# A change to a kernel

A Trainium2 kernel in raw Bass. Each change is traced through the code before it is run; then its result is given, and at the end why.

## The inputs

From the reference program:

~~~python
kernel_name = 'mk_adaln_ffn_d1_seqx_r4_6849df'
_drawn_inputs = setup_inputs
def setup_inputs(seed: int=0):
    np.random.seed(seed)
    _w = jnp.asarray
    def _rec_inputs():
        import jax
        import jax.numpy as jnp
        _rk = jax.random.key(seed)
        x = -7.109e-05 + 0.9999 * jax.random.normal(jax.random.fold_in(_rk, 1), (8, 256, 512), jnp.float32)
        _lenS = 256 - jax.random.randint(jax.random.fold_in(_rk, 7), (8,), 0, max(1, 256 // 4) + 1, jnp.int32)
        _lenS2 = 256 - jax.random.randint(jax.random.fold_in(_rk, 8), (8,), 0, max(1, 256 // 4) + 1, jnp.int32)
        itok_B_0_6 = jax.random.randint(jax.random.fold_in(_rk, 11), (8,), 0, 7, jnp.int32)
        return (x, itok_B_0_6)
    x, itok_B_0_6 = _rec_inputs()
    def _L0_cond_setup():
        import jax, jax.numpy as jnp
        import numpy as np
        B, T, D_IN, D_OUT = (16, 512, 512, 512)
        N_ADAPTERS, RANK = (8, 16)
        key = jax.random.key(seed)
        k_x, k_w, k_a, k_b, k_s, k_idx = jax.random.split(key, 6)
        x = jax.random.normal(k_x, (B, T, D_IN), dtype=jnp.float32)
        W = jax.random.normal(k_w, (D_OUT, D_IN), dtype=jnp.float32) * (1.0 / np.sqrt(D_IN))
        A = jax.random.normal(k_a, (N_ADAPTERS, RANK, D_IN), dtype=jnp.float32) * 0.02
        Bm = jax.random.normal(k_b, (N_ADAPTERS, D_OUT, RANK), dtype=jnp.float32) * 0.02
        scalings = jnp.ones((N_ADAPTERS,), dtype=jnp.float32)
        adapter_idx = jax.random.randint(k_idx, (B,), 0, N_ADAPTERS, dtype=jnp.int32)
        return {'x': x, 'W': W, 'A': A, 'Bm': Bm, 'scalings': scalings, 'adapter_idx': adapter_idx}
    _L0_cond_all = _L0_cond_setup()
    _L0_cond_in = {k: v for k, v in _L0_cond_all.items() if k in ('W', 'A', 'Bm', 'scalings')}
    del _L0_cond_all
    def _L0_ffn_setup():
        import jax, jax.numpy as jnp
        import numpy as np
        B, S, D = (4, 512, 512)
        E, K, M = (8, 2, 256)
        key = jax.random.key(seed)
        k0, k1, k2, k3, k4 = jax.random.split(key, 5)
        d_scale = D ** (-0.5)
        m_scale = M ** (-0.5)
        return {'x': jax.random.normal(k0, (B, S, D), jnp.float32), 'w_gate': jax.random.normal(k1, (D, E), jnp.float32) * d_scale, 'wi_0': jax.random.normal(k2, (E, D, M), jnp.float32) * d_scale, 'wi_1': jax.random.normal(k3, (E, D, M), jnp.float32) * d_scale, 'wo': jax.random.normal(k4, (E, M, D), jnp.float32) * m_scale}
    _L0_ffn_all = _L0_ffn_setup()
    _L0_ffn_in = {k: v for k, v in _L0_ffn_all.items() if k in ('w_gate', 'wi_0', 'wi_1', 'wo')}
    del _L0_ffn_all
    return {'x': x, 'itok_B_0_6': itok_B_0_6, 'L0_cond_W': _L0_cond_in['W'], 'L0_cond_A': _L0_cond_in['A'], 'L0_cond_Bm': _L0_cond_in['Bm'], 'L0_cond_scalings': _L0_cond_in['scalings'], 'L0_ffn_w_gate': _L0_ffn_in['w_gate'], 'L0_ffn_wi_0': _L0_ffn_in['wi_0'], 'L0_ffn_wi_1': _L0_ffn_in['wi_1'], 'L0_ffn_wo': _L0_ffn_in['wo']}
def setup_inputs(seed=0):
    import zlib
    import numpy as np
    out = dict(_drawn_inputs(seed))
    spreads = {'L0_cond_scalings': (1.0, 0.543)}
    factors = {}
    for name, (base, spread) in spreads.items():
        noise = np.random.default_rng([zlib.crc32(name.encode()), seed]).standard_normal(out[name].shape)
        drawn = base * np.exp(spread * noise) if base else spread * noise
        out[name] = jnp.asarray(drawn.astype(out[name].dtype))
    for name, factor in factors.items():
        out[name] = (out[name] * factor).astype(out[name].dtype)
    return out
~~~

## The kernel

This version passes the check below. Parts that the changes do not touch are left out, as marked.

~~~python
import numpy as np
import concourse.bass as bass
from concourse import mybir
from concourse.alu_op_type import AluOpType as ALU
F32, F32R = mybir.dt.float32, mybir.dt.float32r
BF16, I32, U32 = mybir.dt.bfloat16, mybir.dt.int32, mybir.dt.uint32
ACT = mybir.ActivationFunctionType
AX = mybir.AxisListType
P = 128
BATCHES, SEQ, D = 8, 256, 512
TOKENS = BATCHES * SEQ
KD = D // P
ADAPTERS, RANK = 8, 16
EXPERTS, TOP, M = 8, 2, 256
KM = M // P
GROUPS = 3
AROWS = GROUPS * 2 * RANK
ROWS = AROWS + 2 * EXPERTS
THIRD = 2 * RANK
PIECES = KD + KM
PAIRS = PIECES // 2
BLOCKS = TOKENS // P
ENTRIES = BLOCKS * TOP
TILES = TOP * TOKENS // P + EXPERTS - 1
VALUES = 5
Y_RING, Y_SLOTS = 3, 4
SCRATCH = 4096
WARM = 9
EARLY_TILES = YG_SLOTS = GROUP = 4
EARLY_PAIRS = 3 * PAIRS
LATE_PAIRS = {-1: (9,), 0: (10, 11), 1: (12, 13), 2: (14, 15), 3: (16, 17), 4: (18, 19), 5: (20,), 6: (21,), 7: (22,), 8: (23,)}
FIRST_TILE = [TILES - min(TILES, (min(EXPERTS - e, TOP) * TOKENS + (P - 1) * (EXPERTS - e)) // P) for e in range(EXPERTS)]
FIRST_TILE[EXPERTS - 1] = TILES - BLOCKS
FIRST_TILE[EXPERTS - 2] = TILES - 2 * BLOCKS
C_EXPERT = 0
C_THR = C_EXPERT + EXPERTS
C_TILE = C_THR + BLOCKS
C_BASE = C_TILE + 40
C_SUM = C_BASE + 40
C_BLOCK = C_SUM + BLOCKS * EXPERTS
C_ROW = C_BLOCK + ENTRIES
C_GATE = C_ROW + 1
C_ADAPTER = C_GATE + EXPERTS
C_SAME = C_ADAPTER + 1
C_IOTA = C_SAME + 2 * RANK
C_TILE2 = C_IOTA + 2 * P
C_UPPER = C_TILE2 + 2 * TILES
C_INDEX = C_UPPER + P
C_SCALING = C_INDEX + BATCHES
C_W_GATE = C_SCALING + ADAPTERS
C_EYE = C_W_GATE + KD * EXPERTS
C_ALL = C_EYE + EXPERTS
L_IDENT, L_PAD, L_ALL = 0, P, P + 40
def constants(adapter, scalings, w_gate):
# ... lines 55 to 62 left out
    c[AROWS:ROWS, C_GATE:C_GATE + EXPERTS] = np.tile(np.eye(EXPERTS), (2, 1))
# ... lines 64 to 76 left out
def build(nc, xT, x, wT, w, a_all, b_rows, b_all, experts, consts, late_consts, zeros, out):
    y_rows = nc.dram_tensor("y_rows", (TOKENS, D), F32).ap()
    start = nc.sbuf_base + (-nc.sbuf_base) % 64
    def size(shape, dt):
        n = {BF16: 2}.get(dt, 4)
        for s in shape[1:]:
            n *= s
        return n + (-n) % 32
    top = [start]
    def put(name, shape, dt, at=None):
        if at is None:
            at = top[0]
            top[0] += size(shape, dt)
        return nc.alloc_sbuf_tensor_at(name, shape, dt, offset=at)
# ... lines 91 to 100 left out
    top[0] = start + 3 * one_expert + BATCHES * 2 * KD * SEQ * 4
    xa_st = put("xa_st", [AROWS, BATCHES, SEQ], F32R)
    assert top[0] <= start + 6 * one_expert
    top[0] = start + 6 * one_expert
    w_nat = put("w_nat", [P, KD, D], F32, top[0])
# ... lines 106 to 108 left out
    b_nat = put("b_nat", [P, KD, ADAPTERS * RANK], F32)
    assert top[0] <= start + 7 * one_expert
    top[0] = start + 3 * one_expert
# ... lines 112 to 117 left out
    top[0] = start + 7 * one_expert
    wt_hi = put("wt_hi", [P, KD, D], F32R)
    wt_raw = put("wt_raw", [P, KD, D], F32, top[0])
    wt_lo = put("wt_lo", [P, KD, D], F32R)
    y_sb = put("y_sb", [P, Y_SLOTS, D], F32)
    g8 = put("g8", [EXPERTS, D + ADAPTERS * RANK], F32, top[0] - 2 * D * 4)
    assert top[0] <= end_weights
    top[0] = end_weights
    lconst = put("lconst", [P, L_ALL], F32)
    ident, pad_row = lconst[:, L_IDENT:L_IDENT + P], lconst[:, L_PAD:L_PAD + TILES]
# ... lines 128 to 135 left out
    yg = put("yg", [P, YG_SLOTS, D], F32)
    yt_hi = put("yt_hi", [P, 2, KD, P], F32R)
    yt_lo = put("yt_lo", [P, 2, KD, P], F32R)
    inter = put("inter", [P, M], F32)
# ... lines 140 to 143 left out
    top[0] = shared
# ... lines 145 to 176 left out
    place = put("place", [P, EXPERTS, BLOCKS], F32)
# ... lines 178 to 200 left out
    idx_f = put("idx_f", [P, TILES], F32, a_hl_at + 832)
    def const(c, n, rows=P):
        return sconst[0:rows, c:c + n]
    wg = const(C_W_GATE, KD * EXPERTS).rearrange("p (k e) -> p k e", k=KD)
    adapter_b = const(C_INDEX, BATCHES).bitcast(I32)
    scal_b = const(C_SCALING, ADAPTERS, AROWS)
    bank = [nc.alloc_psum_tensor(f"bank{i}", [P, 512], F32) for i in range(8)]
    ps_y = bank[0:Y_RING]
    ps_xa = [bank[3][0:ROWS, 0:SEQ], bank[4][0:ROWS, 0:SEQ]]
    ps_log = [bank[5 + i][:, 0:2 * EXPERTS].rearrange("p (j e) -> p j e", j=2) for i in range(2)]
    ps_g8 = [bank[7][0:EXPERTS], bank[6][0:EXPERTS, 256:256 + ADAPTERS * RANK]]
    ps_wg = bank[5][:, 64:64 + KD * EXPERTS]
    ps_g = bank[6][:, 64:64 + EXPERTS]
    ps_gate = bank[6][0:2 * RANK, 128:128 + BATCHES * EXPERTS]
# ... lines 215 to 218 left out
    ps_h, ps_o = [bank[3], bank[4]], [bank[5], bank[6]]
    ps_yt, ps_it = [bank[7], bank[2]], bank[1]
    S = nc.alloc_semaphore
# ... lines 222 to 228 left out
    y_stored = [S(f"y_stored{i}") for i in range(Y_SLOTS)]
# ... lines 230 to 232 left out
    added = [S("added0"), S("added1")]
    wait_carried = S("wait_carried")
    setup_done, dve_chain, scal_done = S("setup_done"), S("dve_chain"), S("scal_done")
    g8_done, g8_copied = S("g8_done"), S("g8_copied")
    gate_product, gate_copied = S("gate_product"), S("gate_copied")
    w_gate_done, w_gate_hi, w_gate_lo = S("w_gate_done"), S("w_gate_hi"), S("w_gate_lo")
    wt_hi_done, wt_lo_done = S("wt_hi_done"), S("wt_lo_done")
    x_hi_done, x_lo_done = S("x_hi_done"), S("x_lo_done")
    a_hi_done, a_lo_done, a_ready = S("a_hi_done"), S("a_lo_done"), S("a_ready")
    b_hi_done, b_lo_done = S("b_hi_done"), S("b_lo_done")
    xa_done, xl_done, xa_hi_done, xa_lo_done = S("xa_done"), S("xl_done"), S("xa_hi_done"), S("xa_lo_done")
    y_done, y_copied = S("y_done"), S("y_copied")
    logits_done, gap_done, gap_exp_done, chosen_done = S("logits_done"), S("gap_done"), S("gap_exp_done"), S("chosen_done")
    choice_done = S("choice_done")
    rank_done, onehots_done, list_done, tables_done = S("rank_done"), S("onehots_done"), S("list_done"), S("tables_done")
    ones_done, w_hi_done, w_lo_done = S("ones_done"), S("w_hi_done"), S("w_lo_done")
    t_yt, t_yt_hi, t_yt_lo = S("t_yt"), S("t_yt_hi"), S("t_yt_lo")
    t_up, t_silu, t_inter = S("t_up"), S("t_silu"), S("t_inter")
    t_it, t_it_hi, t_it_lo = S("t_it"), S("t_it_hi"), S("t_it_lo")
    t_down, t_scaled = S("t_down"), S("t_scaled")
    T0, T1 = 10, TILES - 1
    assert (T1 - T0) % 2 == 0
    def known(i):
        return isinstance(i, int)
    def ok(i):
        return not known(i) or 0 <= i < TILES
    def steps(engine, body):
        for t in range(-2, T0):
            body(t, t % 2)
        with engine.Fori(T0 // 2, (T1 + 1) // 2) as q:
            body(q * 2, 0)
            body(q * 2 + 1, 1)
        for t in range(T1, TILES + 3):
            body(t, t % 2)
    def pair(u):
        return u // PAIRS, u % PAIRS
    def late_pairs(t):
        return LATE_PAIRS.get(t, ()) if known(t) else ()
    def x_parts(b):
        return b + 2
    def hi(e, i, n=1):
        if not known(e):
            return weights[:, bass.ds(e, 1), i:i + n].rearrange("p e i n -> p (e i n)")
        return weights[:, e, i:i + n].rearrange("p i n -> p (i n)")
    def lo(e, i, n=1):
        return hi(e, PIECES + i, n)
    def loaded(e, i, n=1):
        return raw[e][:, i:i + n].rearrange("p i n -> p (i n)")
    block = nc.Block()
    with block:
        @block.sync
        def _(sp):
            def load_x(b):
                sp.dma_start(x_raw[b][:], xT[b]).then_inc(x_in[b], 16)
            def load_x0(half):
                k = slice(2 * half, 2 * half + 2)
                sp.dma_start(x_raw[0][:, k], xT[0, :, k]).then_inc(x0_in[half], 16)
            def load_wt(k):
                sp.dma_start(wt_raw[:, k], wT[k]).then_inc(wt_in[k], 16)
            def load_pair(e, i):
                sp.dma_start(loaded(e, 2 * i, 2), experts[i][e]).then_inc(pair_in[e][i], 16)
            def load_expert(e):
                for i in range(PAIRS):
                    load_pair(e, i)
            def store_y(tb):
                sp.wait_ge(y_copied, tb + 1)
                sp.dma_start(y_rows[tb * P:(tb + 1) * P, :], y_sb[:, tb % Y_SLOTS]).then_inc(y_stored[tb % Y_SLOTS], 16)
            def start_out(part):
                rows = slice(part * 2 * P, (part + 1) * 2 * P)
                sp.dma_start(out[rows, :], x[rows, :]).then_inc(out_is_x, 16)
            def fill(first, last):
                rows = slice(first * P, last * P)
                sp.dma_start(y_rows[rows, :], x[rows, :]).then_inc(y_filled, 16)
            def group_stored(g):
                for i in range(GROUP):
                    sp.wait_ge(y_stored[i], 16 * (g + 1))
                sp.sem_inc(y_groups, 1)
            load_x0(0)
# ... lines 311 to 314 left out
            load_wt(3)
            sp.dma_start(sconst[:], consts).then_inc(const_in, 16)
            sp.dma_start(w_nat[:], w).then_inc(w_nat_in, 16)
            load_x(1)
            sp.dma_start(b_nat[:], b_all).then_inc(b_nat_in, 16)
            sp.dma_start(a_raw[:], a_all).then_inc(a_in, 16)
            sp.dma_start(b_raw[:], b_rows).then_inc(b_in, 16)
# ... lines 322 to 369 left out
        def _(act):
            def split_x0(half):
                k = slice(2 * half, 2 * half + 2)
                act.wait_ge(x0_in[half], 16)
                nc.scalar.copy(x_hi[0][:, k], x_raw[0][:, k]).then_inc(x_hi_done, 1)
            def split_wt(k):
                act.wait_ge(wt_in[k], 16)
                nc.scalar.copy(wt_hi[:, k], wt_raw[:, k]).then_inc(wt_hi_done, 1)
            def split_x(b):
                act.wait_ge(x_in[b], 16)
                nc.scalar.copy(x_hi[b][:], x_raw[b][:]).then_inc(x_hi_done, 1)
            def scale_xa(b):
                act.wait_ge(xa_done, b + 1)
                if b >= 2:
                    act.wait_ge(logits_done, b - 1)
                    act.wait_ge(xa_lo_done, b - 1)
                nc.scalar.activation(xl[:, b % 2], ps_xa[b % 2], ACT.Copy, scale=scal[:, b:b + 1]).then_inc(xl_done, 1)
                nc.scalar.activation(xa_st[:, b], ps_xa[b % 2][0:AROWS], ACT.Copy, scale=scal[0:AROWS, b:b + 1]).then_inc(xa_hi_done, 1)
            def split_pair(u):
                e, i = pair(u)
                act.wait_ge(pair_in[e][i], 16)
                nc.scalar.copy(hi(e, 2 * i, 2), loaded(e, 2 * i, 2)).then_inc(w_hi_done, 1)
            def copy_y(tb):
                act.wait_ge(y_done, tb + 1)
                if tb >= Y_SLOTS:
                    act.wait_ge(y_stored[tb % Y_SLOTS], 16 * (tb // Y_SLOTS))
                nc.scalar.copy(y_sb[:, tb % Y_SLOTS], ps_y[tb % Y_RING][:]).then_inc(y_copied, 1)
            def copy_b(b):
                act.wait_ge(b_turned, b + 1)
                nc.scalar.copy(b_st[:, b], ps_b).then_inc(b_copied, 1)
            split_x0(0)
            split_wt(0)
# ... lines 402 to 405 left out
            split_x(1)
            act.wait_ge(a_in, 16)
            nc.scalar.copy(a_cat[:, :, :, 0, :], a_raw[:]).then_inc(a_hi_done, 1)
            act.wait_ge(b_in, 16)
            nc.scalar.copy(b_hl[:, 0], b_raw[:]).then_inc(b_hi_done, 1)
            act.wait_ge(g8_done, 1)
            nc.scalar.copy(g8[:, 0:D], ps_g8[0]).then_inc(g8_copied, 1)
            act.wait_ge(g8_done, 2)
            nc.scalar.copy(g8[:, D:], ps_g8[1]).then_inc(g8_copied, 1)
            split_x(2)
            act.wait_ge(w_gate_done, 1)
            for s in range(2):
                final = nc.scalar.copy(a_hl[:, s, :, AROWS:AROWS + EXPERTS], ps_wg.rearrange("p (k e) -> p k e", k=KD))
            final.then_inc(w_gate_hi, 1)
            split_x(3)
            split_x(4)
            act.wait_ge(scal_done, 1)
            scale_xa(0)
            copy_b(0)
# ... lines 425 to 447 left out
            copy_y(5)
            act.wait_ge(gap_done, 1)
            nc.scalar.activation(gap_exp[:], gap[:], ACT.Exp).then_inc(gap_exp_done, 1)
            split_pair(1)
            split_pair(2)
            for tb in range(6, BLOCKS):
                copy_y(tb)
                if tb == 6:
                    nc.scalar.activation(silu_in[:], sconst[:, 0:1], ACT.Silu)
                if tb - 3 < EARLY_PAIRS:
                    split_pair(tb - 3)
            def scale_out(t, par):
                if ok(t - 2):
                    last = known(t) and t - 2 == TILES - 1
                    act.wait_ge(t_down, t - 1)
                    if not (known(t) and t - 2 < 2):
                        act.wait_ge(added[par], (t - par) * 8)
                    i = slice(t - 2, t - 1) if known(t) else bass.ds(t - 2, 1)
                    if last:
                        nc.scalar.activation(scaled[:, par, 0:D // 2], ps_o[par][:, 0:D // 2], ACT.Copy, scale=w_tile[:, i])
                        act.wait_ge(t_down, t)
                        nc.scalar.activation(scaled[:, par, D // 2:D], ps_h[1 - par][:, D // 2:D], ACT.Copy, scale=w_tile[:, i]).then_inc(t_scaled, 1)
                    else:
                        nc.scalar.activation(scaled[:, par], ps_o[par][:], ACT.Copy, scale=w_tile[:, i]).then_inc(t_scaled, 1)
            def high_inter(t, par):
                if ok(t - 1):
                    act.wait_ge(t_it, t)
                    if not (known(t) and t - 1 < 2):
                        act.wait_ge(t_down, t - 2)
                    nc.scalar.copy(it_hi[:, (par + 1) % 2], ps_it[:, 0:M].rearrange("p (k n) -> p k n", k=KM)).then_inc(t_it_hi, 1)
            def step(t, par):
                if ok(t - 1):
                    act.wait_ge(t_up, t)
                    if not (known(t) and t - 1 < 1):
                        act.wait_ge(t_it, t - 1)
                    nc.scalar.activation(inter[:], ps_h[(par + 1) % 2][:, 0:M], ACT.Silu).then_inc(t_silu, 1)
                if ok(t + 1):
                    act.wait_ge(t_yt, t + 2)
                    if not (known(t) and t < 1):
                        act.wait_ge(t_up, t)
                    nc.scalar.copy(yt_hi[:, (par + 1) % 2], ps_yt[(par + 1) % 2][:].rearrange("p (k n) -> p k n", k=KD)).then_inc(t_yt_hi, 1)
                if known(t) and t >= TILES:
                    high_inter(t, par)
                    scale_out(t, par)
                else:
                    scale_out(t, par)
                    high_inter(t, par)
                for u in late_pairs(t):
                    split_pair(u)
            steps(act, step)
        @block.vector
        def _(dve):
            chained = [0]
            def chain(ins):
                chained[0] += 1
                ins.then_inc(dve_chain, 1)
                dve.wait_ge(dve_chain, chained[0])
            V = nc.vector
            V.memset(ones[:], 1.0).then_inc(ones_done, 1)
            V.memset(one8[:], 1.0)
            V.memset(scal[AROWS:ROWS], 1.0)
            def low(out, whole, high):
                return V.tensor_tensor(out, whole, high.bitcast(F32), ALU.subtract)
            def split_x0(half):
                k = slice(2 * half, 2 * half + 2)
                dve.wait_ge(x_hi_done, half + 1)
                low(x_lo[0][:, k], x_raw[0][:, k], x_hi[0][:, k]).then_inc(x_lo_done, 1)
            def split_wt(k):
                dve.wait_ge(wt_hi_done, k + 1)
                low(wt_lo[:, k], wt_raw[:, k], wt_hi[:, k]).then_inc(wt_lo_done, 1)
            def split_x(b):
                dve.wait_ge(x_hi_done, x_parts(b))
                low(x_lo[b][:], x_raw[b][:], x_hi[b][:]).then_inc(x_lo_done, 1)
            def split_pair(u):
                e, i = pair(u)
                dve.wait_ge(w_hi_done, u + 1)
                low(lo(e, 2 * i, 2), loaded(e, 2 * i, 2), hi(e, 2 * i, 2)).then_inc(w_lo_done, 1)
            def split_xa(b):
                dve.wait_ge(xa_hi_done, b + 1)
                rows = slice(THIRD, 2 * THIRD)
                low(xa_st[rows, b], xl[rows, b % 2], xa_st[rows, b]).then_inc(xa_lo_done, 1)
            def choose(b):
                dve.wait_ge(logits_done, b + 1)
                log = ps_log[b % 2]
                V.max(best[:, 2 * b], log[:, 0])
                chain(V.max(best[:, 2 * b + 1], log[:, 1]))
                V.max_index(best_at[:, 2 * b], best[:, 2 * b], log[:, 0])
                V.max_index(best_at[:, 2 * b + 1], best[:, 2 * b + 1], log[:, 1]).then_inc(choice_done, 1)
# ... lines 536 to 552 left out
            V.tensor_reduce(scal[0:AROWS], scal_oh[:], AX.X, ALU.add).then_inc(scal_done, 1)
            V.tensor_copy(upper[:], const(C_UPPER, P)).then_inc(setup_done, 1)
            V.tensor_copy(iota2[:], const(C_IOTA, 2 * P))
            V.tensor_copy(tile2[:], const(C_TILE2, 2 * TILES))
            shape = [P, BATCHES, 2 * RANK]
            V.tensor_scalar(select_r[:, :, 2 * THIRD:4 * THIRD], mask[:].unsqueeze(2).to_broadcast([P, BATCHES, 2 * THIRD]), 0.0, None, ALU.mult)
            for g in (0, 1, 4):
                final = V.tensor_tensor(select_r[:, :, g * THIRD:(g + 1) * THIRD], mask[:].unsqueeze(2).to_broadcast(shape),
                                        const(C_SAME, 2 * RANK).unsqueeze(1).to_broadcast(shape), ALU.mult)
            final.then_inc(b_select, 1)
            split_x(1)
            dve.wait_ge(a_hi_done, 1)
            low(a_cat[:, :, :, 1, :], a_raw[:], a_cat[:, :, :, 0, :]).then_inc(a_lo_done, 1)
            dve.wait_ge(b_hi_done, 1)
            low(b_hl[:, 1], b_raw[:], b_hl[:, 0]).then_inc(b_lo_done, 1)
            split_x(2)
            dve.wait_ge(w_gate_done, 1)
            V.tensor_copy(g_all[:], ps_g).then_inc(gate_copied, 1)
            dve.wait_ge(w_gate_hi, 1)
            for s in range(2):
                final = low(a_hl[:, s, :, AROWS + EXPERTS:ROWS], ps_wg.rearrange("p (k e) -> p k e", k=KD), a_hl[:, s, :, AROWS:AROWS + EXPERTS])
            final.then_inc(w_gate_lo, 1)
            split_x(3)
            dve.wait_ge(gate_product, 1)
            V.tensor_copy(gate[0:2 * RANK].rearrange("p b e -> p (b e)"), ps_gate).then_inc(gate_copied, 1)
            split_x(4)
            split_xa(0)
# ... lines 580 to 635 left out
            def is_slot(out, table, n, at):
                shape = [P, ENTRIES // 2, n, 2]
                return V.tensor_tensor(out, table.rearrange("p (n two) -> p n two", two=2).unsqueeze(1).to_broadcast(shape),
                                       at.rearrange("p (i two) -> p i two", two=2).unsqueeze(2).to_broadcast(shape), ALU.is_equal)
# ... lines 640 to 672 left out
            for u in range(PAIRS):
                split_pair(u)
            dve.wait_ge(list_done, 1)
            dve.wait_ge(late_in, 16)
            chain(V.tensor_copy(sums[:].rearrange("p v t -> p (v t)"), ps_list))
            V.tensor_tensor(w_tile[:], sums[:, 2], sums[:, 3], ALU.add)
# ... lines 679 to 681 left out
            chain(V.tensor_copy(idx_s[:], idx_f[:]))
            V.tensor_scalar(idx_g[:], idx_s[:], TOKENS - 1, None, ALU.bitwise_and).then_inc(tables_done, 1)
            for u in range(PAIRS, EARLY_PAIRS):
                split_pair(u)
            def step(t, par):
                if ok(t - 1):
                    dve.wait_ge(t_silu, t)
                    V.tensor_tensor(inter[:], inter[:], ps_h[(par + 1) % 2][:, M:2 * M], ALU.mult).then_inc(t_inter, 1)
                if ok(t + 1):
                    dve.wait_ge(t_yt_hi, t + 2)
                    s = (par + 1) % 2
                    low(yt_lo[:, s], ps_yt[s][:].rearrange("p (k n) -> p k n", k=KD), yt_hi[:, s]).then_inc(t_yt_lo, 1)
                if ok(t - 1):
                    dve.wait_ge(t_it_hi, t)
                    s = (par + 1) % 2
                    low(it_lo[:, s], ps_it[:, 0:M].rearrange("p (k n) -> p k n", k=KM), it_hi[:, s]).then_inc(t_it_lo, 1)
                for u in late_pairs(t):
                    split_pair(u)
            steps(dve, step)
        @block.gpsimd
        def _(pool):
            def carry_wait():
                pool.sem_inc(wait_carried, 1)
            def adapter_of(b):
                return pool.value_load(adapter_b[0:1, b:b + 1], min_val=0, max_val=ADAPTERS - 1)
            def gather_a(b):
                a = adapter_of(b)
                if b >= 2:
                    pool.wait_ge(xa_done, b - 1)
                shape = [P, KD, GROUPS, 2 * RANK]
                picked_a = a_cat[:, :, bass.ds(a, 1)].rearrange("p k a c r -> p k a (c r)").to_broadcast(shape)
                nc.gpsimd.tensor_copy(a_hl[:, b % 2, :, 0:AROWS].rearrange("p k (g c) -> p k g c", g=GROUPS), picked_a.bitcast(F32)).then_inc(a_ready, 1)
            pool.wait_ge(const_in, 16)
            pool.wait_ge(a_lo_done, 1)
            for b in range(BATCHES):
                gather_a(b)
            pool.dma_start(lconst[:], late_consts).then_inc(late_in, 16)
            for i in range(2):
                pool.dma_start(out[TOKENS + i * P:TOKENS + (i + 1) * P], zeros[i * P:(i + 1) * P]).then_inc(added[i], 16)
            pool.wait_ge(tables_done, 2)
            def gather(t):
                s = t % YG_SLOTS
                if t >= YG_SLOTS:
                    pool.wait_ge(t_yt, t - YG_SLOTS + 1)
                if t < EARLY_TILES:
                    needed = pool.value_load(need_i[0:1, t:t + 1], min_val=1, max_val=BLOCKS // GROUP)
                    pool.wait_ge(y_groups, needed)
                elif t == EARLY_TILES:
                    pool.wait_ge(y_groups, BLOCKS // GROUP)
                carry_wait()
                pool.indirect_dma_start(yg[:, s], None, y_rows, bass.IndirectOffsetOnAxis(idx_g[:, t:t + 1], 0)).then_inc(yg_in[s], 16)
            def scatter(t):
                s = t % 2
                if t >= 1:
                    before = pool.value_load(wait_i[0:1, t:t + 1], min_val=16, max_val=16 * TILES)
                pool.wait_ge(t_scaled, t + 1)
                if t == 0:
                    pool.wait_ge(out_is_x, 16 * BLOCKS // 2)
                pool.wait_ge(added[s], 16 + 16 * (t // 2))
                if t >= 1:
                    pool.wait_ge(added[1 - s], before)
                carry_wait()
                pool.indirect_dma_start(out, bass.IndirectOffsetOnAxis(idx_s[:, t:t + 1], 0), scaled[:, s], None,
                                        compute_op=ALU.add).then_inc(added[s], 16)
            for t in range(EARLY_TILES):
                gather(t)
            for t in range(1, TILES + 3):
                if EARLY_TILES <= t + 3 < TILES:
                    gather(t + 3)
                if 0 <= t - 3:
                    scatter(t - 3)
        @block.tensor
        def _(pe):
            mm = nc.tensor.matmul
            def first_product(b):
                pe.wait_ge(x_lo_done, x_parts(b))
                pe.wait_ge(a_ready, b + 1)
                if b >= 2:
                    pe.wait_ge(xa_hi_done, b - 1)
                for k in range(KD):
                    mm(ps_xa[b % 2], a_hl[:, b % 2, k], x_hi[b][:, k], start=(k == 0), stop=False)
                    final = mm(ps_xa[b % 2], a_hl[:, b % 2, k], x_lo[b][:, k], start=False, stop=(k == KD - 1))
                final.then_inc(xa_done, 1)
            def base(b, j, chunks=range(KD), passes=(0, 1, 2)):
                tb = 2 * b + j
                if b > 0 and chunks[0] == 0:
                    pe.wait_ge(x_lo_done, x_parts(b))
                    if tb >= Y_RING:
                        pe.wait_ge(y_copied, tb - Y_RING + 1)
                cols = slice(j * P, (j + 1) * P)
                for k in chunks:
                    for n in passes:
                        mm(ps_y[tb % Y_RING][:], (x_lo if n == 2 else x_hi)[b][:, k, cols], (wt_lo if n == 1 else wt_hi)[:, k],
                           start=(k == 0 and n == 0), stop=False)
            def base0_high(k):
                pe.wait_ge(x_hi_done, k // 2 + 1)
                pe.wait_ge(wt_hi_done, k + 1)
                base(0, 0, (k,), (0,))
                base(0, 1, (k,), (0,))
            def base0_low(k):
                pe.wait_ge(x_lo_done, k // 2 + 1)
                pe.wait_ge(wt_lo_done, k + 1)
                base(0, 0, (k,), (1, 2))
                base(0, 1, (k,), (1, 2))
            def turn_b(b):
                pe.wait_ge(b_lo_done, 1)
                pe.wait_ge(b_select, 1)
                if b > 0:
                    pe.wait_ge(b_copied, b)
                mm(ps_b, select_r[:, b, 0:AROWS], b_hl[:, 0], start=True, stop=False)
                mm(ps_b, select_r[:, b, 2 * THIRD:5 * THIRD], b_hl[:, 1], start=False, stop=True).then_inc(b_turned, 1)
            def delta(b):
                pe.wait_ge(xa_lo_done, b + 1)
                pe.wait_ge(b_copied, b + 1)
                for j in range(2):
                    mm(ps_y[(2 * b + j) % Y_RING][:], xa_st[:, b, j * P:(j + 1) * P], b_st[:, b], start=False, stop=True).then_inc(y_done, 1)
            def logits(b):
                pe.wait_ge(xl_done, b + 1)
                if b >= 2:
                    pe.wait_ge(choice_done, b - 1)
                for j in range(2):
                    final = mm(ps_log[b % 2][:, j], xl[:, b % 2, j * P:(j + 1) * P], gate[:, b], start=True, stop=True)
                final.then_inc(logits_done, 1)
            pe.wait_ge(ones_done, 1)
            for _ in range(WARM):
# ... lines 807 to 814 left out
            base0_low(3)
            pe.wait_ge(const_in, 16)
            pe.wait_ge(w_nat_in, 16)
            for k in range(KD):
                final = mm(ps_g8[0], wg[:, k], w_nat[:, k], start=(k == 0), stop=(k == KD - 1))
            final.then_inc(g8_done, 1)
            pe.wait_ge(b_nat_in, 16)
            for k in range(KD):
                final = mm(ps_g8[1], wg[:, k], b_nat[:, k], start=(k == 0), stop=(k == KD - 1))
            final.then_inc(g8_done, 1)
            base(1, 0, (0, 1))
            pe.wait_ge(g8_copied, 2)
            for c in range(KD):
                nc.tensor.transpose(ps_wg[:, c * EXPERTS:(c + 1) * EXPERTS], g8[:, c * P:(c + 1) * P], const(C_EYE, EXPERTS, EXPERTS))
            nc.tensor.transpose(ps_g, g8[:, D:], const(C_EYE, EXPERTS, EXPERTS)).then_inc(w_gate_done, 1)
            base(1, 0, (2, 3))
            pe.wait_ge(gate_copied, 1)
            for b in range(BATCHES):
                final = mm(ps_gate[:, b * EXPERTS:(b + 1) * EXPERTS], select[:, b], g_all[:], start=True, stop=True)
            final.then_inc(gate_product, 1)
            pe.wait_ge(w_gate_lo, 1)
            first_product(0)
# ... lines 837 to 870 left out
            mm(ps_rank, upper[:], all_chosen, start=True, stop=True)
            mm(ps_count, ones[:], all_chosen, start=True, stop=True).then_inc(rank_done, 1)
            delta(2)
            base(3, 0)
            base(3, 1)
            delta(3)
            for b in range(4, BATCHES):
                base(b, 0)
                if b == 5:
                    pe.wait_ge(onehots_done, 1)
                    for i in range(ENTRIES):
                        final = mm(ps_list, r_eq[:, i // 2, :, i % 2], q_val[:, i // 2, :, :, i % 2].rearrange("p v t -> p (v t)"), start=(i == 0), stop=(i == ENTRIES - 1))
                    final.then_inc(list_done, 1)
                base(b, 1)
                delta(b)
            def split(e):
                pe.wait_ge(w_lo_done, PAIRS * (e + 1))
            pe.wait_ge(tables_done, 1)
            pe.wait_ge(late_in, 16)
            def expert_of(t):
                return pe.value_load(expert_i[0:1, t:t + 1], min_val=0, max_val=EXPERTS - 1)
            def down_product(out, par, e, n, cols):
                k = n // 3
                left = (it_lo if n % 3 == 1 else it_hi)[:, par, k]
                right = (lo if n % 3 == 2 else hi)(e, KD + k)
                return mm(out[:, cols], left, right[:, cols], start=(n == 0), stop=(n == 3 * KM - 1))
            def down(t, par, e, products):
                for n in products:
                    final = down_product(ps_o[par], par, e, n, slice(0, D))
                if products[-1] == 3 * KM - 1:
                    final.then_inc(t_down, 1)
            def last_down(t, par, e):
                for half in range(2):
                    for n in range(3 * KM):
                        final = down_product((ps_o[par], ps_h[1 - par])[half], par, e, n, slice(half * D // 2, (half + 1) * D // 2))
                    final.then_inc(t_down, 1)
            def step(t, par):
                if ok(t):
                    for e in range(EXPERTS):
                        if FIRST_TILE[e] == t:
                            split(e)
                    e_up = expert_of(t)
                if ok(t - 2):
                    e_down = expert_of(t - 2)
                    pe.wait_ge(t_it_lo, t - 1)
                    if t - 2 >= 2:
                        pe.wait_ge(t_scaled, t - 3)
                    if t < TILES:
                        down(t, par, e_down, range(3 * KM))
                    elif t == TILES:
                        down(t, par, e_down, range(3 * KM - 1))
                    else:
                        last_down(t, par, e_down)
                if ok(t + 1):
                    s = (t + 1) % YG_SLOTS
                    pe.wait_ge(yg_in[s], 16 * ((t + 1) // YG_SLOTS + 1))
                    if t == 0:
                        pe.wait_ge(y_copied, BLOCKS - 1)
                    if t + 1 >= 2:
                        pe.wait_ge(t_yt_lo, t)
                    for k in range(KD):
                        final = nc.tensor.transpose(ps_yt[(t + 1) % 2][:, k * P:(k + 1) * P], yg[:, s, k * P:(k + 1) * P], ident)
                    final.then_inc(t_yt, 1)
                if ok(t - 1):
                    pe.wait_ge(t_inter, t)
                    if t - 1 >= 1:
                        pe.wait_ge(t_it_lo, t - 1)
                    for k in range(KM):
                        final = nc.tensor.transpose(ps_it[:, k * P:(k + 1) * P], inter[:, k * P:(k + 1) * P], ident)
                    final.then_inc(t_it, 1)
                if t == TILES:
                    down(t, par, e_down, range(3 * KM - 1, 3 * KM))
                if ok(t):
                    pe.wait_ge(t_yt_lo, t + 1)
                    if t >= 2:
                        pe.wait_ge(t_inter, t - 1)
                    for k in range(KD):
                        mm(ps_h[par][:], yt_hi[:, par, k], hi(e_up, k), start=(k == 0), stop=False)
                        mm(ps_h[par][:], yt_lo[:, par, k], hi(e_up, k), start=False, stop=False)
                        final = mm(ps_h[par][:], yt_hi[:, par, k], lo(e_up, k), start=False, stop=(k == KD - 1))
                    final.then_inc(t_up, 1)
            for t in range(-2, TILES + 3):
                step(t, t % 2)
def kernel(**inputs):
# ... lines 955 to 976 left out
    for name, v in arrays.items():
        v = np.ascontiguousarray(v)
        given[f"in_{name}"] = v
        aps[name] = nc.dram_tensor(f"in_{name}", v.shape, mybir.dt.from_np(v.dtype), kind="ExternalInput").ap()
    out = nc.dram_tensor("out_0", (TOKENS + 2 * P, D), F32, kind="ExternalOutput").ap()
# ... lines 982 to 985 left out
~~~

## The check

Each version is built for the chip and then run in the instruction-level simulator with its race detector on. The run must end, and the outputs must be finite and agree with the reference within bounds. A version can fail by a data race, a semaphore race, a deadlock, NaN or inf, wrong values, a read of memory that it has not written, or a refusal by the build. The simulator fills memory that was never written with NaN and refuses most reads of bytes that still belong to an earlier tile. The race detector takes semaphore waits and drains, with what follows from them, as order. Queue order serves between TensorE's matmuls and transposes, except in the row-tile case below; on another engine it does not order a compute instruction's write after an earlier compute instruction's read, whatever the distance. It also counts as data races, when nothing orders them, two engines on one PSUM bank and 32-partition quadrant, reads included; two matmuls from different row tiles of one tiling mode into one bank and quadrant; and two Pool instructions in which different Q7 cores both read or both write the same 16 partitions, the cores being counted from each operand's start partition. A wait on an engine's compute instruction covers its earlier compute instructions. Most reads of SBUF or PSUM bytes last written under another tensor's name are refused, padding included.

## Change 1, to the kernel above

~~~diff
--- before.py
+++ after.py
@@ -27,8 +27,9 @@
 SCRATCH = 4096
 WARM = 9
 EARLY_TILES = YG_SLOTS = GROUP = 4
-EARLY_PAIRS = 3 * PAIRS
-LATE_PAIRS = {-1: (9,), 0: (10, 11), 1: (12, 13), 2: (14, 15), 3: (16, 17), 4: (18, 19), 5: (20,), 6: (21,), 7: (22,), 8: (23,)}
+EARLY_PAIRS = 4 * PAIRS
+LATE_PAIRS = {0: (12,), 1: (13,), 2: (14, 15), 3: (16,), 4: (17,), 5: (18, 19), 6: (20,), 7: (21,), 8: (22,), 9: (23,)}
+LOW_LATER = (15, 19)
 FIRST_TILE = [TILES - min(TILES, (min(EXPERTS - e, TOP) * TOKENS + (P - 1) * (EXPERTS - e)) // P) for e in range(EXPERTS)]
 FIRST_TILE[EXPERTS - 1] = TILES - BLOCKS
 FIRST_TILE[EXPERTS - 2] = TILES - 2 * BLOCKS
@@ -120,7 +121,6 @@
     wt_raw = put("wt_raw", [P, KD, D], F32, top[0])
     wt_lo = put("wt_lo", [P, KD, D], F32R)
     y_sb = put("y_sb", [P, Y_SLOTS, D], F32)
-    g8 = put("g8", [EXPERTS, D + ADAPTERS * RANK], F32, top[0] - 2 * D * 4)
     assert top[0] <= end_weights
     top[0] = end_weights
     lconst = put("lconst", [P, L_ALL], F32)
@@ -208,7 +208,6 @@
     ps_y = bank[0:Y_RING]
     ps_xa = [bank[3][0:ROWS, 0:SEQ], bank[4][0:ROWS, 0:SEQ]]
     ps_log = [bank[5 + i][:, 0:2 * EXPERTS].rearrange("p (j e) -> p j e", j=2) for i in range(2)]
-    ps_g8 = [bank[7][0:EXPERTS], bank[6][0:EXPERTS, 256:256 + ADAPTERS * RANK]]
     ps_wg = bank[5][:, 64:64 + KD * EXPERTS]
     ps_g = bank[6][:, 64:64 + EXPERTS]
     ps_gate = bank[6][0:2 * RANK, 128:128 + BATCHES * EXPERTS]
@@ -233,7 +232,6 @@
     added = [S("added0"), S("added1")]
     wait_carried = S("wait_carried")
     setup_done, dve_chain, scal_done = S("setup_done"), S("dve_chain"), S("scal_done")
-    g8_done, g8_copied = S("g8_done"), S("g8_copied")
     gate_product, gate_copied = S("gate_product"), S("gate_copied")
     w_gate_done, w_gate_hi, w_gate_lo = S("w_gate_done"), S("w_gate_hi"), S("w_gate_lo")
     wt_hi_done, wt_lo_done = S("wt_hi_done"), S("wt_lo_done")
@@ -241,12 +239,13 @@
     a_hi_done, a_lo_done, a_ready = S("a_hi_done"), S("a_lo_done"), S("a_ready")
     b_hi_done, b_lo_done = S("b_hi_done"), S("b_lo_done")
     xa_done, xl_done, xa_hi_done, xa_lo_done = S("xa_done"), S("xl_done"), S("xa_hi_done"), S("xa_lo_done")
-    y_done, y_copied = S("y_done"), S("y_copied")
+    y_done, y_copied, last_y_copied = S("y_done"), S("y_copied"), S("last_y_copied")
     logits_done, gap_done, gap_exp_done, chosen_done = S("logits_done"), S("gap_done"), S("gap_exp_done"), S("chosen_done")
     choice_done = S("choice_done")
     rank_done, onehots_done, list_done, tables_done = S("rank_done"), S("onehots_done"), S("list_done"), S("tables_done")
     ones_done, w_hi_done, w_lo_done = S("ones_done"), S("w_hi_done"), S("w_lo_done")
     t_yt, t_yt_hi, t_yt_lo = S("t_yt"), S("t_yt_hi"), S("t_yt_lo")
+    half_yt_hi, half_yt_lo = S("half_yt_hi"), S("half_yt_lo")
     t_up, t_silu, t_inter = S("t_up"), S("t_silu"), S("t_inter")
     t_it, t_it_hi, t_it_lo = S("t_it"), S("t_it_hi"), S("t_it_lo")
     t_down, t_scaled = S("t_down"), S("t_scaled")
@@ -295,7 +294,10 @@
                 for i in range(PAIRS):
                     load_pair(e, i)
             def store_y(tb):
-                sp.wait_ge(y_copied, tb + 1)
+                if tb == BLOCKS - 1:
+                    sp.wait_ge(last_y_copied, 1)
+                else:
+                    sp.wait_ge(y_copied, tb + 1)
                 sp.dma_start(y_rows[tb * P:(tb + 1) * P, :], y_sb[:, tb % Y_SLOTS]).then_inc(y_stored[tb % Y_SLOTS], 16)
             def start_out(part):
                 rows = slice(part * 2 * P, (part + 1) * 2 * P)
@@ -408,15 +410,11 @@
             nc.scalar.copy(a_cat[:, :, :, 0, :], a_raw[:]).then_inc(a_hi_done, 1)
             act.wait_ge(b_in, 16)
             nc.scalar.copy(b_hl[:, 0], b_raw[:]).then_inc(b_hi_done, 1)
-            act.wait_ge(g8_done, 1)
-            nc.scalar.copy(g8[:, 0:D], ps_g8[0]).then_inc(g8_copied, 1)
-            act.wait_ge(g8_done, 2)
-            nc.scalar.copy(g8[:, D:], ps_g8[1]).then_inc(g8_copied, 1)
-            split_x(2)
             act.wait_ge(w_gate_done, 1)
             for s in range(2):
                 final = nc.scalar.copy(a_hl[:, s, :, AROWS:AROWS + EXPERTS], ps_wg.rearrange("p (k e) -> p k e", k=KD))
             final.then_inc(w_gate_hi, 1)
+            split_x(2)
             split_x(3)
             split_x(4)
             act.wait_ge(scal_done, 1)
@@ -450,12 +448,15 @@
             nc.scalar.activation(gap_exp[:], gap[:], ACT.Exp).then_inc(gap_exp_done, 1)
             split_pair(1)
             split_pair(2)
-            for tb in range(6, BLOCKS):
+            for tb in range(6, BLOCKS - 1):
                 copy_y(tb)
                 if tb == 6:
                     nc.scalar.activation(silu_in[:], sconst[:, 0:1], ACT.Silu)
-                if tb - 3 < EARLY_PAIRS:
+                if tb - 3 < 3 * PAIRS:
                     split_pair(tb - 3)
+                if tb == 13:
+                    for u in range(3 * PAIRS, EARLY_PAIRS):
+                        split_pair(u)
             def scale_out(t, par):
                 if ok(t - 2):
                     last = known(t) and t - 2 == TILES - 1
@@ -485,7 +486,12 @@
                     act.wait_ge(t_yt, t + 2)
                     if not (known(t) and t < 1):
                         act.wait_ge(t_up, t)
-                    nc.scalar.copy(yt_hi[:, (par + 1) % 2], ps_yt[(par + 1) % 2][:].rearrange("p (k n) -> p k n", k=KD)).then_inc(t_yt_hi, 1)
+                    k = slice(0, KD)
+                    whole = ps_yt[(par + 1) % 2][:].rearrange("p (k n) -> p k n", k=KD)
+                    if known(t) and t == -1:
+                        nc.scalar.copy(yt_hi[:, 0, 0:KD // 2], whole[:, 0:KD // 2]).then_inc(half_yt_hi, 1)
+                        k = slice(KD // 2, KD)
+                    nc.scalar.copy(yt_hi[:, (par + 1) % 2, k], whole[:, k]).then_inc(t_yt_hi, 1)
                 if known(t) and t >= TILES:
                     high_inter(t, par)
                     scale_out(t, par)
@@ -565,13 +571,13 @@
             low(a_cat[:, :, :, 1, :], a_raw[:], a_cat[:, :, :, 0, :]).then_inc(a_lo_done, 1)
             dve.wait_ge(b_hi_done, 1)
             low(b_hl[:, 1], b_raw[:], b_hl[:, 0]).then_inc(b_lo_done, 1)
-            split_x(2)
             dve.wait_ge(w_gate_done, 1)
             V.tensor_copy(g_all[:], ps_g).then_inc(gate_copied, 1)
             dve.wait_ge(w_gate_hi, 1)
             for s in range(2):
                 final = low(a_hl[:, s, :, AROWS + EXPERTS:ROWS], ps_wg.rearrange("p (k e) -> p k e", k=KD), a_hl[:, s, :, AROWS:AROWS + EXPERTS])
             final.then_inc(w_gate_lo, 1)
+            split_x(2)
             split_x(3)
             dve.wait_ge(gate_product, 1)
             V.tensor_copy(gate[0:2 * RANK].rearrange("p b e -> p (b e)"), ps_gate).then_inc(gate_copied, 1)
@@ -683,20 +689,33 @@
             V.tensor_scalar(idx_g[:], idx_s[:], TOKENS - 1, None, ALU.bitwise_and).then_inc(tables_done, 1)
             for u in range(PAIRS, EARLY_PAIRS):
                 split_pair(u)
+            dve.wait_ge(y_done, BLOCKS)
+            dve.wait_ge(y_stored[(BLOCKS - 1) % Y_SLOTS], 16 * ((BLOCKS - 1) // Y_SLOTS))
+            V.tensor_copy(y_sb[:, (BLOCKS - 1) % Y_SLOTS], ps_y[(BLOCKS - 1) % Y_RING][:]).then_inc(last_y_copied, 1)
             def step(t, par):
                 if ok(t - 1):
                     dve.wait_ge(t_silu, t)
                     V.tensor_tensor(inter[:], inter[:], ps_h[(par + 1) % 2][:, M:2 * M], ALU.mult).then_inc(t_inter, 1)
+                for u in late_pairs(t - 1):
+                    if u in LOW_LATER:
+                        split_pair(u)
                 if ok(t + 1):
+                    s = (par + 1) % 2
+                    k = slice(0, KD)
+                    whole = ps_yt[s][:].rearrange("p (k n) -> p k n", k=KD)
+                    if known(t) and t == -1:
+                        dve.wait_ge(half_yt_hi, 1)
+                        low(yt_lo[:, 0, 0:KD // 2], whole[:, 0:KD // 2], yt_hi[:, 0, 0:KD // 2]).then_inc(half_yt_lo, 1)
+                        k = slice(KD // 2, KD)
                     dve.wait_ge(t_yt_hi, t + 2)
-                    s = (par + 1) % 2
-                    low(yt_lo[:, s], ps_yt[s][:].rearrange("p (k n) -> p k n", k=KD), yt_hi[:, s]).then_inc(t_yt_lo, 1)
+                    low(yt_lo[:, s, k], whole[:, k], yt_hi[:, s, k]).then_inc(t_yt_lo, 1)
                 if ok(t - 1):
                     dve.wait_ge(t_it_hi, t)
                     s = (par + 1) % 2
                     low(it_lo[:, s], ps_it[:, 0:M].rearrange("p (k n) -> p k n", k=KM), it_hi[:, s]).then_inc(t_it_lo, 1)
                 for u in late_pairs(t):
-                    split_pair(u)
+                    if u not in LOW_LATER:
+                        split_pair(u)
             steps(dve, step)
         @block.gpsimd
         def _(pool):
@@ -730,26 +749,29 @@
                     pool.wait_ge(y_groups, BLOCKS // GROUP)
                 carry_wait()
                 pool.indirect_dma_start(yg[:, s], None, y_rows, bass.IndirectOffsetOnAxis(idx_g[:, t:t + 1], 0)).then_inc(yg_in[s], 16)
-            def scatter(t):
+            def others(t):
+                return pool.value_load(wait_i[0:1, t:t + 1], min_val=16, max_val=16 * TILES)
+            def scatter(t, before):
                 s = t % 2
-                if t >= 1:
-                    before = pool.value_load(wait_i[0:1, t:t + 1], min_val=16, max_val=16 * TILES)
-                pool.wait_ge(t_scaled, t + 1)
                 if t == 0:
                     pool.wait_ge(out_is_x, 16 * BLOCKS // 2)
                 pool.wait_ge(added[s], 16 + 16 * (t // 2))
                 if t >= 1:
                     pool.wait_ge(added[1 - s], before)
+                pool.wait_ge(t_scaled, t + 1)
                 carry_wait()
                 pool.indirect_dma_start(out, bass.IndirectOffsetOnAxis(idx_s[:, t:t + 1], 0), scaled[:, s], None,
                                         compute_op=ALU.add).then_inc(added[s], 16)
             for t in range(EARLY_TILES):
                 gather(t)
-            for t in range(1, TILES + 3):
-                if EARLY_TILES <= t + 3 < TILES:
+            for t in range(1, TILES):
+                if t + 3 < TILES:
                     gather(t + 3)
                 if 0 <= t - 3:
-                    scatter(t - 3)
+                    scatter(t - 3, others(t - 3) if t > 3 else None)
+            waits = [others(t) for t in range(TILES - 3, TILES)]
+            for t in range(TILES - 3, TILES):
+                scatter(t, waits[t - TILES + 3])
         @block.tensor
         def _(pe):
             mm = nc.tensor.matmul
@@ -815,19 +837,14 @@
             base0_low(3)
             pe.wait_ge(const_in, 16)
             pe.wait_ge(w_nat_in, 16)
-            for k in range(KD):
-                final = mm(ps_g8[0], wg[:, k], w_nat[:, k], start=(k == 0), stop=(k == KD - 1))
-            final.then_inc(g8_done, 1)
+            for c in range(KD):
+                for k in range(KD):
+                    mm(ps_wg[:, c * EXPERTS:(c + 1) * EXPERTS], w_nat[:, k, c * P:(c + 1) * P], wg[:, k], start=(k == 0), stop=(k == KD - 1))
             pe.wait_ge(b_nat_in, 16)
             for k in range(KD):
-                final = mm(ps_g8[1], wg[:, k], b_nat[:, k], start=(k == 0), stop=(k == KD - 1))
-            final.then_inc(g8_done, 1)
-            base(1, 0, (0, 1))
-            pe.wait_ge(g8_copied, 2)
-            for c in range(KD):
-                nc.tensor.transpose(ps_wg[:, c * EXPERTS:(c + 1) * EXPERTS], g8[:, c * P:(c + 1) * P], const(C_EYE, EXPERTS, EXPERTS))
-            nc.tensor.transpose(ps_g, g8[:, D:], const(C_EYE, EXPERTS, EXPERTS)).then_inc(w_gate_done, 1)
-            base(1, 0, (2, 3))
+                final = mm(ps_g, b_nat[:, k], wg[:, k], start=(k == 0), stop=(k == KD - 1))
+            final.then_inc(w_gate_done, 1)
+            base(1, 0)
             pe.wait_ge(gate_copied, 1)
             for b in range(BATCHES):
                 final = mm(ps_gate[:, b * EXPERTS:(b + 1) * EXPERTS], select[:, b], g_all[:], start=True, stop=True)
@@ -889,36 +906,47 @@
             pe.wait_ge(late_in, 16)
             def expert_of(t):
                 return pe.value_load(expert_i[0:1, t:t + 1], min_val=0, max_val=EXPERTS - 1)
-            def down_product(out, par, e, n, cols):
+            def down_product(out, par, e, n, cols, first, last):
                 k = n // 3
                 left = (it_lo if n % 3 == 1 else it_hi)[:, par, k]
                 right = (lo if n % 3 == 2 else hi)(e, KD + k)
-                return mm(out[:, cols], left, right[:, cols], start=(n == 0), stop=(n == 3 * KM - 1))
+                return mm(out[:, cols], left, right[:, cols], start=first, stop=last)
             def down(t, par, e, products):
                 for n in products:
-                    final = down_product(ps_o[par], par, e, n, slice(0, D))
+                    final = down_product(ps_o[par], par, e, n, slice(0, D), n == 0, n == 3 * KM - 1)
                 if products[-1] == 3 * KM - 1:
                     final.then_inc(t_down, 1)
             def last_down(t, par, e):
+                order = [n for n in range(3 * KM) if n % 3 != 1] + [n for n in range(3 * KM) if n % 3 == 1]
                 for half in range(2):
-                    for n in range(3 * KM):
-                        final = down_product((ps_o[par], ps_h[1 - par])[half], par, e, n, slice(half * D // 2, (half + 1) * D // 2))
+                    for n in order:
+                        if n == 1:
+                            pe.wait_ge(t_it_lo, t - 1)
+                        final = down_product((ps_o[par], ps_h[1 - par])[half], par, e, n, slice(half * D // 2, (half + 1) * D // 2),
+                                             n == order[0], n == order[-1])
                     final.then_inc(t_down, 1)
+            def turn_inter(t):
+                pe.wait_ge(t_inter, t)
+                if t - 1 >= 1:
+                    pe.wait_ge(t_it_lo, t - 1)
+                for k in range(KM):
+                    final = nc.tensor.transpose(ps_it[:, k * P:(k + 1) * P], inter[:, k * P:(k + 1) * P], ident)
+                final.then_inc(t_it, 1)
             def step(t, par):
                 if ok(t):
-                    for e in range(EXPERTS):
-                        if FIRST_TILE[e] == t:
-                            split(e)
                     e_up = expert_of(t)
                 if ok(t - 2):
                     e_down = expert_of(t - 2)
-                    pe.wait_ge(t_it_lo, t - 1)
+                    if t - 2 == TILES - 1:
+                        pe.wait_ge(t_it_hi, t - 1)
+                    else:
+                        pe.wait_ge(t_it_lo, t - 1)
                     if t - 2 >= 2:
                         pe.wait_ge(t_scaled, t - 3)
                     if t < TILES:
                         down(t, par, e_down, range(3 * KM))
                     elif t == TILES:
-                        down(t, par, e_down, range(3 * KM - 1))
+                        down(t, par, e_down, range(4))
                     else:
                         last_down(t, par, e_down)
                 if ok(t + 1):
@@ -931,20 +959,25 @@
                     for k in range(KD):
                         final = nc.tensor.transpose(ps_yt[(t + 1) % 2][:, k * P:(k + 1) * P], yg[:, s, k * P:(k + 1) * P], ident)
                     final.then_inc(t_yt, 1)
-                if ok(t - 1):
-                    pe.wait_ge(t_inter, t)
-                    if t - 1 >= 1:
-                        pe.wait_ge(t_it_lo, t - 1)
-                    for k in range(KM):
-                        final = nc.tensor.transpose(ps_it[:, k * P:(k + 1) * P], inter[:, k * P:(k + 1) * P], ident)
-                    final.then_inc(t_it, 1)
+                if ok(t - 1) and t != 1:
+                    turn_inter(t)
                 if t == TILES:
-                    down(t, par, e_down, range(3 * KM - 1, 3 * KM))
+                    down(t, par, e_down, range(4, 3 * KM))
                 if ok(t):
-                    pe.wait_ge(t_yt_lo, t + 1)
+                    for e in range(EXPERTS):
+                        if FIRST_TILE[e] == t:
+                            split(e)
+                    if t == 0:
+                        pe.wait_ge(half_yt_lo, 1)
+                    else:
+                        pe.wait_ge(t_yt_lo, t + 1)
                     if t >= 2:
                         pe.wait_ge(t_inter, t - 1)
                     for k in range(KD):
+                        if t == 0 and k == KD // 2:
+                            pe.wait_ge(t_yt_lo, 1)
+                        if t == 1 and k == 1:
+                            turn_inter(t)
                         mm(ps_h[par][:], yt_hi[:, par, k], hi(e_up, k), start=(k == 0), stop=False)
                         mm(ps_h[par][:], yt_lo[:, par, k], hi(e_up, k), start=False, stop=False)
                         final = mm(ps_h[par][:], yt_hi[:, par, k], lo(e_up, k), start=False, stop=(k == KD - 1))
~~~

### Trace

1. Hunks in the diff's order.
- Constants: EARLY_PAIRS 9 → 12, a new LATE_PAIRS, LOW_LATER = (15, 19).
- `g8`, `ps_g8`, `g8_done` and `g8_copied` are removed. `last_y_copied`, `half_yt_hi` and `half_yt_lo` are new.
- SP: `store_y(15)` waits on `last_y_copied`.
- ACT: g8 copies gone, `split_x(2)` after the gate copies, `copy_y` stops at 14, pairs 9 to 11 follow `copy_y(13)`, and at t=-1 the `yt_hi` copy is cut into halves.
- DVE: `split_x(2)` moved, a copy of block 15 added, pairs 15 and 19 one step later, and at t=-1 the `yt_lo` subtract is cut into halves.
- Pool: `before` is loaded outside `scatter`, and the `t_scaled` wait comes last.
- PE: direct products into `ps_wg` and `ps_g`, new `last_down` order, `split(e)` later, `turn_inter(1)` inside the up product, down split 4+2 at t=39, half waits at t=0.

2. Gate products. Old: g8 = wgᵀ·w_nat, then transposed per chunk. New: `mm(ps_wg[:, c*8..], w_nat[:, k, c*P:(c+1)*P], wg[:, k])` gives w_natᵀ·wg, [128, 8], the same value. Both operands are F32 in SBUF on 128 partitions. The four groups in bank 5 run one after another, so a `start` that clears the bank's bits harms no open group. `ps_g` is in bank 6. `w_gate_done` sits on the last product, and PE order covers the earlier ones. ACT then reads bank 5 while DVE reads bank 6. DVE reads bank 5 only after `w_gate_hi`, set by ACT's second copy. PE writes `ps_gate` in bank 6 only after `gate_copied` 1. No conflict. No printed line still uses g8.

3. `split_x(2)`. ACT and DVE both keep the batch order 1, 2, 3, so `x_parts(2)` = 4 still names batch 2. The gate products need no x, and `base(1, 0)` needs only x_lo_done 3. No cycle arises.

4. Block 15. ACT's `y_copied` now ends at 15. Printed waiters: base(7,1) needs 15-3+1 = 13, PE at t=0 needs 15, `store_y(14)` needs 15. All are reachable. Bank 15%3 = 0 is written by PE and read by DVE after `y_done` 16. Tile-loop banks are 1 to 7, so bank 0 is free. Slot 3 of `y_sb` held blocks 3, 7 and 11, and 16*(15//4) = 48 covers all three stores. `store_y(15)` waits for `last_y_copied`, which DVE signals before its first step, so the early gathers' `y_groups` can be reached.

5. Early pairs on ACT. tb=6..11 splits pairs 3..8, and tb=13 splits 9..11. Could ACT stall before `copy_y(14)` on `pair_in[3]`? That depends on where SP loads expert 3, in lines left out (322 to 369). They are not guessed at. If SP issues that load before `store_y(14)`, nothing blocks.

6. Late pairs. DVE order: step 0 → 12, step 1 → 13, step 2 → 14, step 3 → 15 then 16, step 4 → 17, step 5 → 18, step 6 → 19 then 20, and 21, 22, 23 at steps 7, 8, 9. The order is ascending, so `w_lo_done` counts match. With TILES = 39, FIRST_TILE = 0,1,2,3,4,5,7,23. Expert 4 needs 15 at t=4 (pair 14 at step 2). Expert 5 needs 18 at t=5: pair 17 ends DVE step 4, which needs only PE's step-4 transposes. Expert 6 needs 21 at t=7: pair 20 ends DVE step 6. No cycle. T0=10 keeps t=9 an int, so pair 23 is not lost.

7. The halves at t=-1. par = -1 % 2 = 1, so (par+1)%2 = 0 and `whole` is `ps_yt[0]`, which is `bank[7]`, all 128 partitions. ACT issues, after `t_yt` 1:
`nc.scalar.copy(yt_hi[:, 0, 0:KD // 2], whole[:, 0:KD // 2]).then_inc(half_yt_hi, 1)`
and then, with k = 2..3 and no intervening wait,
`nc.scalar.copy(yt_hi[:, (par + 1) % 2, k], whole[:, k]).then_inc(t_yt_hi, 1)`.
DVE issues:
`dve.wait_ge(half_yt_hi, 1)` and `low(yt_lo[:, 0, 0:KD // 2], whole[:, 0:KD // 2], yt_hi[...])`.
Is DVE's first read of bank 7 ordered with ACT's second read of it? `half_yt_hi` orders only ACT's first copy before DVE's read. ACT's second copy waits for nothing from DVE, and DVE waits for `t_yt_hi` only after its first `low`. Each half is 2*128 fp32 columns of the same 2 KiB bank, so the columns are disjoint but bank and quadrants are the same. The Trainium skill's PSUM page states that ScalarE-read with VectorE-read on one bank × quadrant raises PSUM_COLLISION, disjoint columns included. The check counts reads too. The old code had one ACT read, then `t_yt_hi`, then one DVE read, so it was ordered. This suspicion does not close: two unordered accesses to bank 7 in all four quadrants.

8. Could an earlier DVE delay serve as order? DVE may arrive late because of the block 15 copy and pairs 3 to 11, but its read is still separated from ACT's second copy by no semaphore. Tile 0's gather may need block 15 stored, which would make DVE ready beforehand and the overlap real in time. Either way no edge exists.

9. PE at t=0. `half_yt_lo` 1 covers k = 0 and 1 of both yt_hi (through `half_yt_hi`) and yt_lo. `t_yt_lo` 1 comes at k=2. Values are right.

10. `turn_inter(1)` inside the t=1 product writes bank 1 while the group is open in bank 4, so its bits are untouched. It needs `t_inter` 1, which follows from `t_up` 1. Block 13's copy out of bank 1 is covered by `y_copied` 15 at t=0. No cycle.

11. The tail. At t=39, products 0..3 then 4..5 keep `start` at 0 and `stop` at 5. `last_down` order is 0,2,3,5,1,4 with `start` on 0 and `stop` on 4, and the wait on `t_it_lo` 39 comes before the first it_lo use. Its second half goes to bank 4, last read by DVE for tile 37 (`t_inter` 38, already waited on). The sum is unchanged.

12. Pool. The loop runs t=1..38, gathers 4..38, scatters 0..35, then 36..38 with three values loaded first. All 39 scatters happen, and each still waits on both `added` semaphores and `t_scaled`. No operand or buffer changes.

13. Weighing. The bank 7 overlap of step 7 holds whatever the hidden lines are, since both engines' instructions around it are printed. The hidden SP load order of step 5 is the only possible rival, a deadlock, and nothing printed supports it. The forecast is that the race detector reports ScalarE and VectorE on bank 7 at step t=-1.

Verdict before the run: it fails with a data race (chance of passing: 5 in 100).

### Result

The version failed with a data race.

~~~text
PsumBankConflict: PSUM bank conflict (core 0): DVE READ(bank7) and the earlier Activation READ(bank7) both use PSUM bank 7, partitions 0-31, and nothing orders them: the earlier instruction is Activation instruction #72 and engine DVE is only synchronized with Activation instructions through #71.
Prior Instruction I-438 : ACT TensorCopy out=[dt.float32r@yt_hi_106_set+256:[[1024, 128], [1, 256]]] in=[dt.float32@bank7_set+256:[[512, 128], [1, 256]]]  update:S[t_yt_hi]++1
Current Instruction I-904 : DVE TensorTensor wait:S[half_yt_hi]>=1 out=[dt.float32r@yt_lo_107_set:[[1024, 128], [1, 256]]] in=[dt.float32@bank7_set:[[512, 128], [1, 256]], dt.float32@yt_hi_106_set:[[1024, 128], [1, 256]]] op=AluOpType.subtract  update:S[half_yt_lo]++1
~~~

## Trying a fix

Step 7 found this: I-904, the first `low` at t=-1, waits only for `half_yt_hi`, while I-438, the second `yt_hi` copy, also reads bank 7. The missing order is that copy before this subtract, and `t_yt_hi` already signals it. PE's half-product start can stay.

~~~diff
--- before.py
+++ after.py
@@ -705,5 +705,5 @@
                     whole = ps_yt[s][:].rearrange("p (k n) -> p k n", k=KD)
                     if known(t) and t == -1:
-                        dve.wait_ge(half_yt_hi, 1)
+                        dve.wait_ge(t_yt_hi, 1)
                         low(yt_lo[:, 0, 0:KD // 2], whole[:, 0:KD // 2], yt_hi[:, 0, 0:KD // 2]).then_inc(half_yt_lo, 1)
                         k = slice(KD // 2, KD)
~~~

Both ACT reads of bank 7 now end before DVE's first read, and PE still begins tile 0 after `half_yt_lo`. ACT's second copy needs nothing from DVE, so no cycle arises. `half_yt_hi` keeps its increment without a waiter, as `wait_carried` does. The remaining risk is a fault that this one hid: SP's left-out load order around expert 3 and block 15, or the tail. Chance of passing: 88 in 100.

The patched version passed the check.

The pass confirms that `t_yt_hi` gives the missing order and that the left-out SP load order does not deadlock; the patched version was not run on a chip. The patch cures the fault. It keeps PE's start after `half_yt_lo`, but gives up the overlap of ACT's second copy with DVE's first subtract, so cutting ACT's copy no longer releases DVE early. Halves in two different banks would allow that overlap.

## Why change 1 failed

The deciding rule stands in the check and on the Trainium skill's PSUM page: two engines on one bank and quadrant need an order, even for two reads of disjoint columns. Before the change, one ACT copy signalled `t_yt_hi` and DVE read only after that wait.

A chip would be harmed when the reads overlap, which the failing version's signalling invites. The page gives colliding readers mostly wrong data. This kernel was not run on a chip.

The trace in hindsight. Step 7 decided it, and step 8 rightly refused to take DVE's lateness as order. One detail of step 12 is false: of the two `added` semaphores, scatter 0 waits only on `added[0]`, because the wait on `added[1 - s]` stands under `if t >= 1`; that was so before the change too, and it has no part in the failure. Step 5 left open whether the SP load order behind `pair_in[3]` could block ACT before `copy_y(14)`. It rested on left-out lines, and the patched version, which keeps the new `EARLY_PAIRS`, settles that it does not deadlock. Its pass also agrees, in the simulator, with what the trace concluded on block 15, the late pairs, `turn_inter(1)`, the tail and Pool.

To carry over. When a PSUM evacuation shared by ScalarE and VectorE is cut into pieces with an early semaphore, check whether the first engine's next piece still reads the same bank and quadrant while the second engine starts; disjoint columns and read-only access do not help.
